# A change to a kernel

A Trainium2 kernel in Tile. Each change is traced through the code before it is run; then its result is given, and at the end why.

## The inputs

From the reference program:

~~~python
kernel_name = 'mk_gnn_resnorm_d4_gnn_r16_8f65f5'
~~~

The reference program's inputs, by name, type and shape:

~~~text
x: float32 [6250, 256]
src: int32 [106250]
dst: int32 [106250]
edge_type_16: int32 [106250]
edge_type_32: int32 [106250]
edge_weight1: float32 [106250, 1]
L0_gnn_W_l: float32 [256, 256]
L0_gnn_b_l: float32 [256]
L0_gnn_W_r: float32 [256, 256]
L0_gnn_gamma: float32 [256]
L0_gnn_beta: float32 [256]
L1_gnn_relvectors: float32 [16, 256]
L1_gnn_w_ih: float32 [768, 256]
L1_gnn_w_hh: float32 [768, 256]
L1_gnn_b_ih: float32 [768]
L1_gnn_b_hh: float32 [768]
L2_gnn_bases: float32 [8, 256, 256]
L2_gnn_w_comp: float32 [32, 8]
L3_gnn_W_qkv: float32 [256, 768]
L3_gnn_W_o: float32 [256, 256]
L3_gnn_ln1_g: float32 [256]
L3_gnn_ln1_b: float32 [256]
L3_gnn_W_i: float32 [256, 1024]
L3_gnn_W_out2: float32 [1024, 256]
L3_gnn_ln2_g: float32 [256]
L3_gnn_ln2_b: float32 [256]
~~~

## The kernel

This version passes the check below. Parts that the changes do not touch are left out, as marked.

~~~python
from contextlib import ExitStack
import numpy as np
import concourse.bass as bass
import concourse.tile as tile
from concourse import mybir
from concourse._compat import with_exitstack
F32 = mybir.dt.float32
F32R = mybir.dt.float32r
BF16 = mybir.dt.bfloat16
I32 = mybir.dt.int32
AF = mybir.ActivationFunctionType
ALU = mybir.AluOpType
# ... lines 13 to 16 left out
PSUM = bass.MemoryType.PSUM
DRAM = bass.MemoryType.DRAM
N, D, E = 6250, 256, 106250
NP = N + 128
K = 16
LB = 43
STEP = 128 * K - LB
G = -(-E // STEP)
NSORT = 1 << 17
OWN = K - 1
G0 = 5
# ... lines 28 to 35 stand in the diff
class _Gnn:
    def __init__(self, ctx, tc, a):
        self.ctx, self.tc, self.nc, self.a = ctx, tc, tc.nc, a
    def setup(self):
        nc, a = self.nc, self.a
        cp = self.cp = self.ctx.enter_context(self.tc.tile_pool(name="const", bufs=1))
        dp = self.ctx.enter_context(self.tc.tile_pool(name="dram", bufs=1, space=DRAM))
        self.t1 = dp.tile([N + G * 128, 2 * D], F32, name="t1")
        self.t2 = dp.tile([NP, D], F32, name="t2")
        self.kv = dp.tile([NP, 2 * D], F32, name="kv")
# ... lines 46 to 51 stand in the diff
        self.own_cf = dp.tile([G, 128, 8], F32, name="own_cf")
        xs = self.xstack = ExitStack()
        ep = self.ep = xs.enter_context(self.tc.tile_pool(name="early", bufs=1, side="right"))
# ... lines 55 to 59 left out
        ngi = self.ngi = cp.tile([128, G + 1], I32, name="ngi")
        nc.scalar.dma_start(ngi, _bc(a["ng"]))
        rel = self.rel0 = ep.tile([128, G0, K], F32, name="rel0")
        iof = self.iof = cp.tile([128, 128], F32, name="iof")
# ... lines 64 to 66 left out
        self.ident = cp.tile([128, 128], F32, name="ident")
# ... lines 68 to 71 left out
        raw = cp.tile([128, G + 1], F32, name="raw")
# ... lines 73 to 79 left out
        with self.tc.tile_pool(name="setup", bufs=1) as sp:
# ... lines 81 to 84 left out
        rows = self.rows = cp.tile([128, G], I32, name="rows")
        with self.tc.tile_pool(name="setup2", bufs=1) as sp:
# ... lines 87 to 90 left out
            nc.vector.tensor_tensor(rf, rf, df, ALU.subtract)
            nc.vector.tensor_tensor(rf, rf, self.msk, ALU.mult)
            nc.vector.tensor_tensor(rf, rf, df, ALU.add)
            nc.vector.tensor_copy(rows, rf)
        xs = self.stack1 = ExitStack()
        self.w1 = xs.enter_context(self.tc.tile_pool(name="w1", bufs=1))
        self.typ = self.w1.tile([128, G, K], F32, name="typ")
        xs = self.gstack = ExitStack()
        xp = xs.enter_context(self.tc.tile_pool(name="own", bufs=1))
        self.carried = xp.tile([128, G, K, 2], F32, name="carried")
        self.own = xp.tile([128, G, 2], F32, name="own")
# ... lines 102 to 108 stand in the diff
        self.ones = cp.tile([128, 1], F32, name="ones")
        nc.vector.memset(self.ones, 1.0)
# ... lines 111 to 114 left out
    def clear(self, g):
        nc = self.nc
        n = NP // G + 1
        r0 = g * n
        n = min(n, NP - r0)
        for t in (self.t1, self.t2, self.kv, self.xq):
            for c in range(0, t.shape[1], 2 * D):
                w = min(2 * D, t.shape[1] - c)
                nc.sync.dma_start(t[r0:r0 + n, c:c + w], self.z[0:n, 0:w])
        if g == 0:
            nc.sync.dma_start(self.a["out"][N:NP], self.z[:, 0:D])
    def node0(self, g):
        return self.nc.values_load(self.ngi[0:1, g:g + 1], engines=SP, min_val=0, max_val=N,
                                   skip_runtime_bounds_check_because=CHECKED)
    def gather(self, out, table, idx):
        return self.nc.gpsimd.indirect_dma_start(out=out, out_offset=None, in_=table,
                                                 in_offset=bass.IndirectOffsetOnAxis(ap=idx, axis=0))
    def norm_stats(self, pool, y, eps):
        nc = self.nc
        n = y.shape[0]
        st = pool.tile([128, 6], F32, name="st")[0:n]
        nc.vector.bn_stats(st, y)
        mv = pool.tile([128, 2], F32, name="mv")[0:n]
# ... lines 138 to 143 left out
    def eps(self, v):
        if self._eps is None:
            self._eps = {}
        if v not in self._eps:
            t = self.cp.tile([128, 1], F32, name=f"eps{len(self._eps)}")
            self.nc.vector.memset(t, v)
            self._eps[v] = t
        return self._eps[v]
    def layer0(self, background):
# ... lines 153 to 155 left out
        with ExitStack() as ctx:
            pool = lambda n, b, **k: ctx.enter_context(tc.tile_pool(name=n, bufs=b, **k))
            wp, sp, wk, sm = pool("l0w", 1), pool("l0s", 16), pool("l0k", 3), pool("l0m", 4)
# ... lines 159 to 171 left out
            st6 = wp.tile([128, 2, G, 6], F32, name="st6")
            weights = self.weights1(ps)
            c = 0
            for g in range(G):
# ... lines 176 to 183 left out
                for j in range(K):
                    t = ring[c % RING]
                    c += 1
                    if j < OWN or early:
                        self.gather(t[:, 0:D], a["x"], src[:, g, j:j + 1])
                        S = sp.tile([128, 128], F32, name="S")
# ... lines 190 to 202 left out
                            pv = ps.tile([128, 2], F32, name="po")
                        S = sp.tile([128, 128], F32, name="S")
# ... lines 205 to 217 left out
                pt = ps.tile([128, 2, 128], F32, name="pt")
# ... lines 219 to 222 left out
                po = ps.tile([128, D], F32, name="po")
# ... lines 224 to 236 left out
                on = wk.tile([128, D], F32, name="on")
                nc.scalar.activation(on, ob, AF.Copy, scale=ss)
                pu = ps.tile([128, 2, 128], F32, name="pt")
# ... lines 240 to 253 left out
            with tc.tile_pool(name="ownp", bufs=1) as op:
# ... lines 255 to 264 left out
            A, B = (self.w1.tile([128, 2], F32, name=n) for n in "AB")
# ... lines 266 to 284 left out
        pt = ps.tile([128, 2, 128], F32, name="pt")[0:G, 0]
# ... lines 286 to 289 left out
    def close_up(self, pp):
# ... lines 291 to 293 left out
        with self.tc.tile_pool(name="close", bufs=1, side="right") as sp:
# ... lines 295 to 297 left out
                def load(name, dt=I32, w=WD + 2):
                    v = tile_(name, dt, w)
                    nc.sync.dma_start(v, a[name][t, 0:n])
                    return v
# ... lines 302 to 315 left out
                sh, n1, m, P = tile_("sh"), tile_("n1", F32, WD + 1), tile_("m"), tile_("P")
# ... lines 317 to 350 left out
                def turned(out, v, add=None):
                    pt = pp.tile([128, 4, 128], F32, name="pt")[:, :, 0:n]
                    for j in range(4):
                        nc.tensor.transpose(pt[:, j], v[:, 128 * j:128 * j + 128], self.ident[0:n, 0:n])
                    out = out[:, GB * t:GB * t + n // 4].rearrange("p g (q j) -> p j g q", j=4)
                    pt = pt.rearrange("p j (g q) -> p j g q", q=4)
                    if add:
                        V.tensor_scalar(out, pt, add, None, ALU.add)
                    elif out.dtype == I32:
                        V.tensor_copy(out, pt)
                    else:
                        nc.scalar.copy(out, pt)
# ... lines 363 to 393 left out
        mv = pool.tile([128, 2, 2], F32, name="mvb")
        for h in range(2):
            nc.vector.bn_aggr(mv[:, h], st6[:, h, 0:g + 1].rearrange("p g t -> p (g t)"))
        half = 64.0 * (g + 1)
# ... lines 398 to 406 left out
    def activate(self):
# ... lines 408 to 414 left out
        with ExitStack() as ctx:
            pool = lambda n, b, **k: ctx.enter_context(tc.tile_pool(name=n, bufs=b, **k))
            wk, sm, ps = pool("l0k2", 3, reuse_waits="tile"), pool("l0m2", 6), pool("l0p2", 4, space=PSUM)
# ... lines 418 to 424 left out
            def turn(q):
                pt[q] = [ps.tile([128, 2, D], F32, name=f"pt{i}") for i in range(2)]
                for i in range(size(q)):
                    p = pt[q][i // 2][:, i % 2]
                    nc.tensor.matmul(p, self.ident, xs[q][:, i], start=True, stop=False)
                    for h in range(2):
                        nc.tensor.matmul(p[:, h * 128:(h + 1) * 128], rT[q][:, h, i], self.ident, start=False, stop=h == 1)
            def stats(q):
                mv[q] = sm.tile([128, B3, 2], F32, name="mvs")
                st = sm.tile([128, B3, 6], F32, name="st")
# ... lines 435 to 438 left out
            def root(q):
                nc.scalar.activation(mv[q][:, 0:size(q), 1], mv[q][:, 0:size(q), 1], AF.Sqrt, bias=self.eps(1e-5))
            def shift(q):
                n = size(q)
                nc.vector.reciprocal(mv[q][:, 0:n, 1], mv[q][:, 0:n, 1])
                nc.vector.scalar_tensor_tensor(mv[q][:, 0:n, 0], mv[q][:, 0:n, 0], -1.0, mv[q][:, 0:n, 1], ALU.mult, ALU.mult)
# ... lines 445 to 452 left out
                hl[q] = wk.tile([128, B3, 2, D], F32R, name="hl")
# ... lines 454 to 473 left out
        wp = self.w1
# ... lines 475 to 490 left out
                pr = ps.tile([128, D], F32, name="po")[0:16]
# ... lines 492 to 502 left out
        load = self.weights2()
# ... lines 504 to 531 left out
                S = sp.tile([128, 128], F32R, name="S")
# ... lines 533 to 549 left out
            def rows(g):
                nr = self.node0(g)
                hl = hls[g] = wk.tile([128, 2, D], F32, name="hl", bufs=3)
                ld = nc.sync.dma_start(hl.rearrange("p h d -> p (h d)"), self.t1[bass.ds(nr, 128), :])
                if g == 0:
                    after_rows(ld.ins)
                for _ in range(6):
                    yield
                h_ = wk.tile([128, D], F32, name="h_", bufs=3)
                nc.vector.tensor_tensor(h_, hl[:, 0], hl[:, 1], ALU.add)
                own[g] = nr, h_
# ... lines 561 to 570 left out
                pt = ps.tile([128, 4, 128], F32, name="pt")
# ... lines 572 to 575 left out
                T = wk.tile([128, 4, 128], F32, name="T")
# ... lines 577 to 609 left out
                st = sm.tile([128, 6], F32, name="st6")
                nc.vector.bn_stats(st, y)
                mv = sm.tile([128, 2], F32, name="mv")
# ... lines 613 to 642 left out
        st = self.stack2 = ExitStack()
        wp = st.enter_context(tc.tile_pool(name="w2", bufs=1, side="right"))
# ... lines 645 to 649 left out
        def load(pool):
            for b in range(8):
                self.split(pool, bases[:, :, b], a["bases"][b].rearrange("(h p) o -> p h o", p=128))
                yield
            for c in range(0, 3 * D, D):
                self.split(pool, Wqkv[:, :, :, c:c + D], a["Wqkv"].rearrange("(h p) o -> p h o", p=128)[:, :, c:c + D])
                yield
            nc.sync.dma_start(b2, _bc(a["ln2"][1:2]))
            wc = pool.tile([96, 8], F32, name="wc")
            for i in range(3):
                nc.sync.dma_start(wc[32 * i:32 * i + 32], a["wcomp"])
            for i in range(3):
                part = slice(32 * i, 32 * i + 32)
                nc.vector.tensor_copy(wc3[part], wc[part])
                for _ in range(i):
                    nc.vector.tensor_tensor(wc[part], wc[part], wc3[part], ALU.subtract)
                    nc.vector.tensor_copy(wc3[part], wc[part])
            yield
        return load
    def split(self, pool, out, src):
        nc = self.nc
        raw = pool.tile([128, 2, D], F32, name="raw", bufs=1)
        nc.sync.dma_start(raw, src)
        nc.scalar.copy(out[:, 0], raw)
        nc.vector.tensor_tensor(out[:, 1], raw, out[:, 0].bitcast(F32), ALU.subtract)
    def windows(self, pp):
# ... lines 676 to 678 left out
        with self.tc.tile_pool(name="winp", bufs=1) as sp:
# ... lines 680 to 683 left out
                pt = pp.tile([128, 4, 128], F32, name="pt").rearrange("p a b -> p (a b)")[:, 0:(g1 - g0) * K]
# ... lines 685 to 690 left out
    def layer2(self):
        nc, tc, a = self.nc, self.tc, self.a
        load = self.weights3()
        with ExitStack() as ctx:
# ... lines 695 to 710 left out
            def at(step, rank, f, *args):
                plan.setdefault(step, []).append((rank, f, args))
            class Group:
# ... lines 714 to 813 left out
                def combine(o, q):
                    if q == 0:
                        o.po = ps.tile([128, D], F32, name="po")
# ... lines 817 to 819 left out
                def stats(o, i):
                    if i == 0:
                        o.y = wk.tile([128, D], F32, name="y")
                        nc.vector.scalar_tensor_tensor(o.y, o.po, 0.0, o.x, ALU.max, ALU.add)
                        o.st = sm.tile([128, 6], F32, name="st")
                        nc.vector.bn_stats(o.st, o.y)
                    elif i == 1:
                        o.mv = sm.tile([128, 2], F32, name="mv")
# ... lines 828 to 830 left out
                def norm(o):
# ... lines 832 to 834 left out
                    o.xq = wk.tile([128, 4, D], F32, name="xq")
                    nc.scalar.activation(o.xq[:, 0], o.y, AF.Identity, bias=mv[:, 0:1], scale=mv[:, 1:2])
                def turn(o):
                    o.pt = ps.tile([128, 2, 128], F32, name="pt")
                    for h in range(2):
                        nc.tensor.transpose(o.pt[:, h], o.xq[:, 0, h * 128:(h + 1) * 128], self_.ident)
                    o.T = wk.tile([128, 2, 2, 128], F32R, name="T")
                    nc.scalar.copy(o.T[:, 0], o.pt)
                    nc.vector.tensor_tensor(o.xq[:, 1], o.xq[:, 0], b2, ALU.add)
                def turn_low(o):
                    nc.vector.tensor_tensor(o.T[:, 1], o.pt, o.T[:, 0].bitcast(F32), ALU.subtract)
                def project(o, i):
                    if i == 0:
                        o.pk = ps.tile([128, 2 * D], F32, name="pk")
                    for c in range(2 * i, 2 * i + 2):
                        h, i, j = small[c]
                        nc.tensor.matmul(o.pk, o.T[:, i, h], Wqkv[:, j, h, D:], start=c == 0, stop=c == 5)
                def query(o, i):
                    if i == 0:
                        o.pq = ps.tile([128, D], F32, name="pt")
                    for c in range(3 * i, 3 * i + 3):
                        h, i, j = small[c]
                        nc.tensor.matmul(o.pq, o.T[:, i, h], Wqkv[:, j, h, 0:D], start=c == 0, stop=c == 5)
                def store_kv(o):
                    kv = wk.tile([128, 2 * D], F32, name="kv")
                    nc.scalar.copy(kv, o.pk)
                    nc.sync.dma_start(self_.kv[bass.ds(o.row, 128), :], kv)
                    o.qh = o.xq[:, 2:4].bitcast(F32R)
                    nc.scalar.copy(o.qh[:, 0], o.pq)
                def store_xq(o):
                    nc.vector.tensor_tensor(o.qh[:, 1], o.pq, o.xq[:, 2], ALU.subtract)
                    nc.sync.dma_start(self_.xq[bass.ds(o.row, 128), :], o.xq.rearrange("p h d -> p (h d)"))
            self_ = self
# ... lines 868 to 874 stand in the diff
                    f(*args)
    def sort(self):
        nc, tc, a = self.nc, self.tc, self.a
        W = NSORT // 128
        with ExitStack() as ctx:
# ... lines 880 to 884 left out
            sp = ctx.enter_context(tc.tile_pool(name="sort", bufs=1, side="right"))
# ... lines 886 to 891 left out
            pi = sp.tile([128, 1], I32, name="pi")
# ... lines 893 to 899 left out
            turn = sp.tile([128, 7], F32, name="turn")
# ... lines 901 to 912 left out
            def transpose():
                for q in range(W // 512):
                    pt = pp.tile([128, 4, 128], F32, name="pt")
                    for i in range(4):
                        nc.tensor.transpose(pt[:, i], buf[cur][:, (4 * q + i) * 128:(4 * q + i + 1) * 128], self.ident)
                    nc.scalar.copy(buf[1 - cur][:, q * 512:(q + 1) * 512], pt.rearrange("p a b -> p (a b)"))
# ... lines 919 to 958 left out
    def by_source(self, buf, pp):
        nc, tc = self.nc, self.tc
        cp = self.cp
# ... lines 962 to 967 left out
        at = lambda off, ap: bass.AP(tensor=keys.tensor, offset=keys.offset + off, ap=ap)
        with tc.tile_pool(name="bysrc", bufs=1) as sp:
# ... lines 970 to 972 left out
            nk = sp.tile([128, G], I32, name="nk")
# ... lines 974 to 983 left out
            n3 = self.n3 = cp.tile([128, G + 1], F32, name="n3")
# ... lines 985 to 1003 left out
                pt = pp.tile([128, 4, 128], F32, name="pt")[0:G, 0]
# ... lines 1005 to 1023 left out
    def pickers(self, g, ps, wk):
        nc = self.nc
        sts = []
        for q in range(6):
# ... lines 1028 to 1031 left out
                        sts.append(wk.tile([128, 2, 4, 128], BF16, name="st", bufs=6))
# ... lines 1033 to 1036 left out
            if q > 1:
                st, n4 = sts[q - 2], min(4, K - 4 * (q - 2))
# ... lines 1039 to 1042 left out
                nc.sync.dma_start(self.pick[g * 4 + q - 2][:, :, 0:n4], st[:, :, 0:n4])
            yield
    def weights3(self):
        nc, tc, a = self.nc, self.tc, self.a
        self.stack3 = ExitStack()
        wp = self.stack3.enter_context(tc.tile_pool(name="l3w", bufs=1))
        def load():
            Wo = wp.tile([128, 2, D], F32, name="Wo")
            nc.sync.dma_start(Wo, a["Wo"].rearrange("(h p) o -> p h o", p=128))
            ln1 = wp.tile([128, 2, 2], F32, name="ln1")
            nc.sync.dma_start(ln1, a["ln1"])
# ... lines 1054 to 1063 stand in the diff
                yield
            steps, carry = [], []
            for i in range(2):
                steps.append(wp.tile([128, 8 * K + 1], F32, name=f"steps{i}"))
# ... lines 1068 to 1087 stand in the diff
            ctx.enter_context(tc.manual_schedule(engines=ORDERED | {mybir.EngineType.Pool}))
            plan = {}
            def at(step, rank, f, *args):
                plan.setdefault(step, []).append((rank, f, args))
            class Group:
                def __init__(o, g):
                    o.g, o.t, o.st, o.ST, o.S, o.vw, o.pq, o.pr = g, {}, {}, {}, {}, {}, {}, {}
                    s = K * g
                    for j in range(K):
                        at(s + j - AHEAD, 0, o.fetch, j)
                        at(s + j * 4 // 5 + 33, 3, o.add, j)
                    for q in range(NQ):
# ... lines 1100 to 1104 left out
                        at(s + (31, 34, 36, 37)[q], 4, o.scale, q)
# ... lines 1106 to 1112 left out
                    at(s + 25, 6, o.back)
                    at(s + 27, 1, o.weigh)
# ... lines 1115 to 1155 stand in the diff
                        o.row = nc.values_load(self_.n3i[0:1, g:g + 1], engines=SP, min_val=0, max_val=N,
                                               skip_runtime_bounds_check_because=CHECKED)
                        Q = wk.tile([128, 2, D], F32, name="Q", bufs=2)
                        nc.sync.dma_start(Q.rearrange("p h d -> p (h d)"), self_.xq[bass.ds(o.row, 128), 2 * D:])
                        o.Q = Q.bitcast(F32R)
                        o.s = wk.tile([128, 8, K], F32, name="s", bufs=3)
                    if j % 4 == 0:
                        o.t[q] = gp.tile([128, 4, 2, D], F32, name="t")
                    self_.gather(o.t[q][:, j % 4].rearrange("p h d -> p (h d)"), self_.kv[0:N], self_.idx3[:, g, j:j + 1])
                def sources(o, q):
# ... lines 1166 to 1172 stand in the diff
                    for j in range(p, min(p + 2, K)):
                        for h in range(2):
                            nc.tensor.matmul(pq[:, j - p], o.ST[j // 4][:, j % 4], o.Q[:, h], start=h == 0, stop=h == 1)
                def multiply(o, p):
# ... lines 1177 to 1180 left out
                    nc.vector.tensor_tensor(o.pr[q][:, i:i + n], o.pq.pop(p)[:, 0:n], o.t[q][:, i:i + n, 0], ALU.mult)
# ... lines 1182 to 1191 left out
                def scan(o):
                    st, s = steps[o.g % 2], o.s
# ... lines 1194 to 1197 left out
                def up(o):
                    pl = o.pl = ps.tile([128, 512], F32, name="pl")
# ... lines 1200 to 1212 left out
                def weigh(o):
# ... lines 1214 to 1220 left out
                    nc.vector.tensor_tensor(s, s, m, ALU.subtract)
                def exp(o):
                    nc.scalar.activation(o.s, o.s, AF.Exp, scale=1.0 / 32.0 ** 0.5)
                    o.weights(0)
                def weights(o, q):
                    n = size(q)
                    vw = o.vw[q] = wk.tile([128, 4, D + 8], F32, name="vw", bufs=3)
                    nc.scalar.copy(vw[:, 0:n, D:], o.s[:, :, 4 * q:4 * q + n].rearrange("p h j -> p j h"))
                def pick(o, q):
# ... lines 1230 to 1236 stand in the diff
                    if q:
                        o.weights(q)
# ... lines 1239 to 1241 left out
                    e.tensor_tensor(vw[:, 0:n, 0:D].rearrange("p j (h d) -> p j h d", h=8),
                                            o.t[q][:, 0:n, 1].rearrange("p j (h d) -> p j h d", h=8),
                                            w[:, :, :, None].to_broadcast([128, n, 8, 32]), ALU.mult)
                def add(o, j):
                    if j == 0:
                        o.pa = ps.tile([128, D + 8], F32, name="pa")
# ... lines 1248 to 1255 stand in the diff
                        nc.vector.reciprocal(o.dn, o.dn)
# ... lines 1257 to 1335 stand in the diff
    def note(self, col, v, op=ALU.max):
        self.nc.vector.tensor_reduce(self.bad[0:v.shape[0], col:col + 1], v, AX.XY if len(v.shape) == 3 else AX.X, ALU.max)
    def check_destinations(self):
        nc, tc = self.nc, self.tc
        W = NSORT // 128
        with tc.tile_pool(name="chk", bufs=1) as sp:
# ... lines 1342 to 1362 left out
            self.note(7, v)
    def check_sources(self):
        nc, tc = self.nc, self.tc
        with tc.tile_pool(name="chk3", bufs=1) as sp:
            c = sp.tile([128, G], F32, name="c")
            nc.vector.tensor_tensor(c, self.n3[:, 1:], self.n3[:, 0:G], ALU.subtract)
            nc.vector.tensor_scalar(c, c, 128.0, None, ALU.is_gt)
            self.note(8, c)
# ... lines 1371 to 1376 stand in the diff
            nc.vector.tensor_scalar(self.bad, self.bad, 0.0, None, ALU.max)
            pv = pp.tile([NBAD, 1], F32, name="pv")
            nc.tensor.matmul(pv, self.bad, self.ones, start=True, stop=True)
            col = sp.tile([NBAD, 1], F32, name="col")
            nc.vector.tensor_copy(col, pv)
            pr = pp.tile([1, NBAD], F32, name="pr")
            nc.tensor.transpose(pr, col, self.ident[0:NBAD, 0:NBAD])
            one = sp.tile([1, 1], F32, name="one")
            nc.vector.tensor_reduce(one, pr, AX.X, ALU.add)
            self.verdict_i = self.cp.tile([1, 1], I32, name="verdict")
            nc.vector.tensor_copy(self.verdict_i, one)
        return nc.values_load(self.verdict_i, min_val=0, max_val=1 << 20, skip_runtime_bounds_check_because="a count")
    def general(self):
# ... lines 1390 to 1395 left out
        with ExitStack() as ctx:
            pool = lambda n, b, **k: ctx.enter_context(tc.tile_pool(name=n, bufs=b, **k))
            wp, wk, ps = pool("gw", 1), pool("gk", 1), pool("gp", 1, space=PSUM)
            dp = pool("gd", 1, space=DRAM)
# ... lines 1400 to 1406 left out
            def load(name, src, shape, **k):
                t = wp.tile(shape, F32, name=name)
                nc.sync.dma_start(t, src)
                return t
# ... lines 1411 to 1416 left out
            def chunk(i, key):
# ... lines 1418 to 1423 left out
                pt = ps.tile([128, 128], F32, name="pt")
                nc.tensor.transpose(pt, kb, self.ident)
                M = wk.tile([128, 128], F32, name="M")
# ... lines 1427 to 1434 left out
                row = wk.tile([128, 1], I32, name="row")
# ... lines 1436 to 1459 left out
            def rows(name, table, i, n, w):
                t = wk.tile([128, w], F32, name=name)
                nc.sync.dma_start(t[0:n], table[bass.ds(i, n), :])
                return t
            def turned(name, v, n):
                w = v.shape[1] // 128
                t = wk.tile([128, w, 128], F32, name=name)
                for h in range(w):
                    pt = ps.tile([128, 128], F32, name="pt")
                    nc.tensor.transpose(pt[:, 0:n], v[0:n, h * 128:(h + 1) * 128], self.ident[0:n, 0:n])
                    nc.vector.tensor_copy(t[:, h, 0:n], pt[:, 0:n])
                return t
# ... lines 1472 to 1499 left out
                po = ps.tile([128, D], F32, name="po")
# ... lines 1501 to 1517 left out
                po = ps.tile([128, D], F32, name="po")
# ... lines 1519 to 1559 left out
                        po = ps.tile([128, D], F32, name="po")
# ... lines 1561 to 1594 left out
                po = ps.tile([128, D], F32, name="po")
# ... lines 1596 to 1603 left out
                    pc = ps.tile([128, D], F32, name="po")
# ... lines 1605 to 1624 left out
                    pt = ps.tile([128, 128], F32, name="pt")
# ... lines 1626 to 1645 left out
            def last(i, n):
                g = rows("g264", accs[D + 8], i, n, D + 8)
                x = rows("x", xs[2], i, n, D)
                d = wk.tile([128, 8], F32, name="s8")
                nc.vector.tensor_scalar(d[0:n], g[0:n, D:], 1e-30, None, ALU.max)
                nc.vector.reciprocal(d[0:n], d[0:n])
                o = wk.tile([128, D], F32, name="o")
                nc.vector.tensor_tensor(heads(o)[0:n], heads(g[:, 0:D])[0:n], d[0:n, :, None].to_broadcast([n, 8, 32]), ALU.mult)
                oT = turned("gT", o, n)
                po = ps.tile([128, D], F32, name="po")
                product(po, list(zip(two(oT), two(Wo))), n)
                p = wk.tile([128, D], F32, name="sq")
                nc.vector.tensor_tensor(p[0:n], po[0:n], x[0:n], ALU.add)
                norm(p, n, 1e-12)
                nc.vector.tensor_tensor(p[0:n], p[0:n], lns[0][0:n], ALU.mult)
                nc.vector.tensor_tensor(p[0:n], p[0:n], lns[1][0:n], ALU.add)
                pT = turned("xT", p, n)
                u = wk.tile([128, 1024], F32, name="u1024")
                for c in range(4):
                    pi = ps.tile([128, D], F32, name="po")
                    product(pi, [(pT[:, k], Wi[:, k, c * D:(c + 1) * D]) for k in range(2)], n)
                    nc.scalar.activation(u[0:n, c * D:(c + 1) * D], pi[0:n], AF.Gelu)
                uT = turned("zT", u, n)
                po = ps.tile([128, D], F32, name="po")
                product(po, list(zip(two(uT), two(Wu))), n)
                y = wk.tile([128, D], F32, name="y")
                nc.vector.tensor_tensor(y[0:n], po[0:n], p[0:n], ALU.add)
                norm(y, n, 1e-12)
                nc.vector.tensor_tensor(y[0:n], y[0:n], lns[2][0:n], ALU.mult)
                nc.vector.tensor_tensor(y[0:n], y[0:n], lns[3][0:n], ALU.add)
                nc.vector.tensor_tensor(y[0:n], y[0:n], x[0:n], ALU.add)
                norm(y, n, 1e-5)
                nc.sync.dma_start(a["out"][bass.ds(i, n), :], y[0:n])
# ... lines 1679 to 1746 left out
        at = STEP * np.arange(2 * GB)[:, None] + (0 if same else WQ) * np.arange(4)[None]
# ... lines 1748 to 1802 left out
~~~

## The check

Each version is built for the chip and then run in the instruction-level simulator with its race detector on. The run must end, and the outputs must be finite and agree with the reference within bounds. A version can fail by a data race, a semaphore race, a deadlock, NaN or inf, wrong values, a read of memory that it has not written, or a refusal by the build. The simulator fills memory that was never written with NaN and refuses most reads of bytes that still belong to an earlier tile. Tile gives a tile its slot at its first write; tiles of one tag take their slots in the order in which the code first writes them, while other ready work may be reordered; a deadlock over slots is found when the kernel is built.

## Change 1, to the kernel above

~~~diff
--- before.py
+++ after.py
@@ -28,8 +28,11 @@
 GB = -(-G // 2)
 WQ = 128 * K // 4
 WD = WQ + LB + 128
-NBAD = 10
+NBAD = 11
+RB = 250
+RH = RB // 2
 BIG = 1.0e30
+READY = [min(G - 1, (RB * (b + 1) + 30) * E // (N * STEP)) for b in range(N // RB)]
 CHECKED = "clamped or a node number"
 def _bc(ap, p=128):
     return bass.AP(tensor=ap.tensor, offset=ap.offset, ap=[[0, p]] + [list(s) for s in ap.ap[1:]])
@@ -46,6 +49,7 @@
         self.xq = dp.tile([NP, 4 * D], F32, name="xq")
         self.lanes = dp.tile([G, 4, 128], F32, name="lanes")
         self.pick = dp.tile([G * 4, 128, 2, 4, 128], BF16, name="pick")
+        self.att = dp.tile([NP, D], F32, name="att")
         self.keys = dp.tile([1, LB + NSORT], F32, name="keys")
         self.types = dp.tile([4 * G, WQ], BF16, name="types")
         self.own_types = dp.tile([G, 128], BF16, name="own_types")
@@ -102,7 +106,7 @@
         self.xp = xs.enter_context(self.tc.tile_pool(name="xp", bufs=4))
         self.residuals = {}
         self.xg = xs.enter_context(self.tc.tile_pool(name="xg", bufs=1)).tile([128, G, D], F32, name="xg")
-        self.z = cp.tile([128, 2 * D], F32, name="z")
+        self.z = xp.tile([128, 2 * D], F32, name="z")
         nc.vector.memset(self.z, 0.0)
         self.bad = cp.tile([128, NBAD], F32, name="bad")
         nc.vector.memset(self.bad, 0.0)
@@ -868,7 +872,7 @@
             terms = [(h, b, i, j) for i, js in ((0, (0, 1)), (1, (0,))) for h in range(2) for b in range(8) for j in js]
             small = [(h, i, j) for i, j in ((0, 0), (0, 1), (1, 0)) for h in range(2)]
             groups = [Group(g) for g in range(G)]
-            for i in range(8):
+            for i in range(6):
                 at(OWN * (4 + i) + 11, 9, next, load, None)
             for step in sorted(plan):
                 for _, f, args in sorted(plan[step], key=lambda e: e[0]):
@@ -1054,10 +1058,6 @@
             g2 = wp.tile([128, D], F32, name="g2")
             nc.sync.dma_start(g2, _bc(a["ln2"][0:1]))
             yield
-            Wi = wp.tile([128, 2, 1024], F32, name="Wi")
-            for h in range(2):
-                nc.sync.dma_start(Wi[:, h], a["Wi"][128 * h:128 * h + 128])
-                yield
             Wu = wp.tile([128, 8, D], F32, name="Wu")
             for h in range(0, 8, 4):
                 nc.sync.dma_start(Wu[:, h:h + 4], a["Wu"].rearrange("(h p) o -> p h o", p=128)[:, h:h + 4])
@@ -1068,20 +1068,20 @@
                 nc.vector.memset(steps[i][:, 8 * K:], -BIG)
                 carry.append(wp.tile([8, 2, 128], F32, name=f"carry{i}"))
                 nc.vector.memset(carry[i], -BIG)
-            self.w3 = Wo, Wi, Wu, ln1, g2, steps, carry
+            self.w3 = Wo, Wu, ln1, g2, steps, carry
             yield
         return load()
     def layer3(self):
         nc, tc, a = self.nc, self.tc, self.a
         NQ = -(-K // 4)
-        AHEAD = 8
+        AHEAD = 6
         self.eps(1e-12)
         with ExitStack() as ctx:
             pool = lambda n, b, **k: ctx.enter_context(tc.tile_pool(name=n, bufs=b, reuse_waits="tile", **k))
             wk, sm, nk = pool("l3k", 2), pool("l3m", 3), pool("l3n", 2)
-            gp = pool("l3g", 11)
+            gp = pool("l3g", 10)
             ps = pool("l3p", 1, space=PSUM)
-            Wo, Wi, Wu, ln1, g2, steps, carry = self.w3
+            Wo, Wu, ln1, g2, steps, carry = self.w3
             flat = lambda v: v.rearrange("p h j -> p (h j)")
             heads = lambda v: v.rearrange("p (h d) -> p h d", h=8)
             size = lambda q: min(4, K - 4 * q)
@@ -1115,41 +1115,7 @@
                     at(s + 28, 6, o.exp)
                     for i in range(3):
                         at(s + 47 + i // 2, (2, 4.5, 1)[i], o.divide, i)
-                    at(s + 50, 4, o.turn_att)
-                    at(s + 52, 4, o.project)
-                    left = G - 1 - g
-                    e = s + K * left
-                    last = lambda n, *v: e + v[left] if left < len(v) else s + n
-                    at(last(54, 53), 0, o.residual)
-                    st = last(56, 53)
-                    for i in range(2):
-                        at(st, 2 + i, o.stats, i)
-                    at(last(60, 54), 7, o.root, 1e-12)
-                    ce = last(64, 55)
-                    at(ce, 4.5, o.center, 0)
-                    at(ce + 1, 1, o.center, 1)
-                    at(last(66, 57), 4, o.turn_pre)
-                    wi, n = last(69, 59, 55), 4 if left < 2 else 2
-                    for c in range(0, 8, n):
-                        at(wi + c, 4, o.widen, c, n)
-                    na = last(75, 66, 60)
-                    for c in range(9):
-                        at(na + (c // 2 if left < 2 else c), 4, o.narrow, c)
-                    st = last(87, 72, 66, 52)
-                    for i in range(2):
-                        at(st, 3 * i, o.stats, i)
-                    at(last(92, 73, 73, 54), 7, o.root, 1e-12)
-                    se = last(99, 75, 75, 59, 49)
-                    for i in range(3):
-                        at(se, 2 + 1.5 * i, o.second, i)
-                    st = last(102, 76, 76, 60, 51)
-                    for i in range(2):
-                        at(st, 2.5 + i, o.stats, i)
-                    at(last(108, 77, 77, 73, 54), 7, o.root, 1e-5)
-                    sh = last(112, 78, 78, 75, 58)
-                    for i in range(2):
-                        at(sh, 2.5 + 1.5 * i, o.shift, i)
-                    at(last(114, 79, 79, 76, 60), 6, o.store)
+                    at(s + 49, 1, o.store)
                 def fetch(o, j):
                     g, q = o.g, j // 4
                     if j == 0:
@@ -1166,7 +1132,7 @@
                     o.st[q] = wk.tile([128, 4, 128], BF16, name="st", bufs=3)
                     nc.sync.dma_start(o.st[q][:, 0:size(q)], self_.pick[o.g * 4 + q][:, 1, 0:size(q)])
                 def turn(o, q):
-                    o.ST[q] = wk.tile([128, 4, 128], F32R, name="ST", bufs=4)
+                    o.ST[q] = wk.tile([128, 4, 128], F32R, name="ST", bufs=3)
                     nc.scalar.copy(o.ST[q][:, 0:size(q)], o.st[q][:, 0:size(q)])
                 def query(o, p):
                     pq = o.pq[p] = ps.tile([128, 2, D], F32, name="pq", bufs=3)
@@ -1230,7 +1196,7 @@
                     o.st[q] = wk.tile([128, 4, 128], BF16, name="sb", bufs=3)
                     nc.sync.dma_start(o.st[q][:, 0:size(q)], self_.pick[o.g * 4 + q][:, 0, 0:size(q)])
                 def spread(o, q):
-                    o.S[q] = wk.tile([128, 4, 128], F32, name="S", bufs=4)
+                    o.S[q] = wk.tile([128, 4, 128], F32, name="S", bufs=3)
                     nc.scalar.copy(o.S[q][:, 0:size(q)], o.st[q][:, 0:size(q)])
                 def scale(o, q):
                     n = size(q)
@@ -1248,8 +1214,6 @@
                     nc.tensor.matmul(o.pa, o.S[j // 4][:, j % 4], o.vw[j // 4][:, j % 4], start=j == 0, stop=j == K - 1)
                 def divide(o, i):
                     if i == 0:
-                        o.x = nk.tile([128, D], F32, name="x")
-                        nc.sync.dma_start(o.x, self_.xq[bass.ds(o.row, 128), 0:D])
                         o.dn = sm.tile([128, 8], F32, name="dn")
                         nc.vector.tensor_scalar(o.dn, o.pa[:, D:], 1e-30, None, ALU.max)
                     elif i == 1:
@@ -1257,79 +1221,148 @@
                     else:
                         o.att = nk.tile([128, D], F32, name="att")
                         nc.vector.tensor_tensor(heads(o.att), heads(o.pa[:, 0:D]), o.dn[:, :, None].to_broadcast([128, 8, 32]), ALU.mult)
+                def store(o):
+                    nc.sync.dma_start(self_.att[bass.ds(o.row, 128), :], o.att)
+            class Block:
+                def __init__(o, b):
+                    o.b = b
+                    ready = [K * g + 49 for g in READY]
+                    pace = K * G / len(READY)
+                    t = max(ready[b], round(pace * b + max(r - pace * i for i, r in enumerate(ready[:-2]))))
+                    ending = b > len(READY) - 3
+                    if b == len(READY) - 1:
+                        t = ready[b]
+                    turn = lambda t: t if ending else t + (12 - t) % K
+                    at(t, 0, o.load)
+                    at(t + 3, 4, o.turn_att)
+                    for i in range(4):
+                        at(t + 4 + i, 4, o.project, i)
+                    at(t + 9, 3, o.residual)
+                    for i in range(2):
+                        at(t + 10 + i, 3, o.stats, i)
+                    t = turn(t + 12)
+                    at(t, 7, o.root, 1e-12)
+                    at(t + 4, 4, o.shift)
+                    at(t + 4, 7, o.center)
+                    at(t + 6, 4, o.turn_pre)
+                    at(t + 8, 4, o.split)
+                    for i in range(12):
+                        at(t + 9 + i, 4, o.widen, i)
+                    for i in range(2):
+                        for c in range(9):
+                            at(t + 18 + 9 * i + c, 4, o.narrow, i, c)
+                    at(t + 35, 7, o.copy)
+                    for i in range(2):
+                        at(t + 37 + i, 3, o.stats, i)
+                    t = turn(t + 39)
+                    at(t, 7, o.root, 1e-12)
+                    at(t + 4, 4, o.shift)
+                    at(t + 4, 7, o.center)
+                    for i in range(2):
+                        at(t + 6 + i, 3, o.second, i)
+                    for i in range(2):
+                        at(t + 8 + i, 3, o.stats, i)
+                    t = turn(t + 10)
+                    at(t, 7, o.root, 1e-5)
+                    at(t + 4, 4, o.shift)
+                    at(t + 4, 7, o.center)
+                    at(t + 5, 6, o.store)
+                def rows(o, table):
+                    return table[RB * o.b:RB * o.b + RB].rearrange("(i p) d -> p i d", i=2)
+                def load(o):
+                    o.att = nk.tile([RH, 2, D], F32, name="rows", bufs=1)
+                    nc.sync.dma_start(o.att, o.rows(self_.att))
+                    o.x = nk.tile([RH, 2, D], F32, name="x", bufs=1)
+                    nc.sync.dma_start(o.x, o.rows(self_.xq[:, 0:D]))
+                def turned(o, v):
+                    pt = ps.tile([128, 2, RB], F32, name="pt")
+                    for h in range(2):
+                        for i in range(2):
+                            nc.tensor.transpose(pt[:, h, i * RH:i * RH + RH], v[:, i, h * 128:(h + 1) * 128], self_.ident[0:RH, 0:RH])
+                    return pt
                 def turn_att(o):
-                    pt = ps.tile([128, 2, 128], F32, name="pt")
-                    for h in range(2):
-                        nc.tensor.transpose(pt[:, h], o.att[:, h * 128:(h + 1) * 128], self_.ident)
-                    o.T = nk.tile([128, 2, 128], F32, name="T")
-                    nc.scalar.copy(o.T, pt)
-                def project(o):
-                    o.po = ps.tile([128, D], F32, name="pt")
-                    for h in range(2):
-                        nc.tensor.matmul(o.po, o.T[:, h], Wo[:, h], start=h == 0, stop=h == 1)
+                    o.T = nk.tile([128, 2, RB], F32, name="T", bufs=1)
+                    nc.scalar.copy(o.T, o.turned(o.att))
+                def project(o, c):
+                    i, h = c // 2, c % 2
+                    if c == 0:
+                        o.po = ps.tile([128, 2, D], F32, name="pt")[0:RH]
+                    nc.tensor.matmul(o.po[:, i], o.T[:, h, i * RH:i * RH + RH], Wo[:, h], start=h == 0, stop=h == 1)
                 def residual(o):
-                    o.y = nk.tile([128, D], F32, name="y")
+                    o.y = nk.tile([RH, 2, D], F32, name="y", bufs=1)
                     nc.vector.tensor_tensor(o.y, o.po, o.x, ALU.add)
                 def stats(o, i):
                     if i == 0:
-                        o.six = sm.tile([128, 6], F32, name="st6")
-                        nc.vector.bn_stats(o.six, o.y)
+                        o.six = sm.tile([RH, 2, 6], F32, name="st6")
+                        o.mv = sm.tile([RH, 2, 2], F32, name="mv", bufs=8)
+                    nc.vector.bn_stats(o.six[:, i], o.y[:, i])
+                    nc.vector.bn_aggr(o.mv[:, i], o.six[:, i])
+                def root(o, e):
+                    nc.scalar.activation(o.mv[:, :, 1], o.mv[:, :, 1], AF.Sqrt, bias=self_.eps(e)[0:RH])
+                def shift(o):
+                    m, r = o.mv[:, :, 0], o.mv[:, :, 1]
+                    nc.vector.reciprocal(r, r)
+                    nc.vector.scalar_tensor_tensor(m, m, -1.0, r, ALU.mult, ALU.mult)
+                def center(o):
+                    for i in range(2):
+                        nc.scalar.activation(o.y[:, i], o.y[:, i], AF.Identity, bias=o.mv[:, i, 0:1], scale=o.mv[:, i, 1:2])
+                def turn_pre(o):
+                    o.pre = nk.tile([128, 2, RB], F32, name="pre", bufs=1)
+                    o.hl = nk.tile([128, 2, 2, RB], F32R, name="hl", bufs=1)
+                    pt = o.turned(o.y)
+                    for h in range(2):
+                        nc.scalar.activation(o.pre[:, h], pt[:, h], AF.Identity, bias=ln1[:, h, 1:2], scale=ln1[:, h, 0:1])
+                    nc.scalar.copy(o.hl[:, 0], o.pre)
+                def split(o):
+                    nc.vector.tensor_tensor(o.hl[:, 1], o.pre, o.hl[:, 0].bitcast(F32), ALU.subtract)
+                def widen(o, n):
+                    c, n = n // 3 * 2, n % 3
+                    if c + n == 0:
+                        o.u = nk.tile([128, 8, RB], F32, name="u", bufs=1)
+                    if n == 0:
+                        o.pi = ps.tile([128, 2, RB], F32, name="pi")
+                    for k in range(4 * n, 4 * n + 4):
+                        i, (h, j, l) = c + k // 6, small[k % 6]
+                        nc.tensor.matmul(o.pi[:, k // 6], Wi[:, j, h, i * 128:(i + 1) * 128], o.hl[:, l, h],
+                                         start=k % 6 == 0, stop=k % 6 == 5)
+                    if n == 2:
+                        nc.scalar.activation(o.u[:, c:c + 2], o.pi, AF.Gelu)
+                def narrow(o, i, c):
+                    if i + c == 0:
+                        o.pu = ps.tile([128, 2, D], F32, name="pu")[0:RH]
+                    half = slice(i * RH, i * RH + RH)
+                    if c < 8:
+                        return nc.tensor.matmul(o.pu[:, i], o.u[:, c, half], Wu[:, c], start=c == 0, stop=False)
+                    for h in range(2):
+                        nc.tensor.matmul(o.pu[:, i, h * 128:(h + 1) * 128], o.pre[:, h, half], self_.ident, start=False, stop=h == 1)
+                def copy(o):
+                    o.y = nk.tile([RH, 2, D], F32, name="y2")
+                    nc.scalar.copy(o.y, o.pu)
+                    o.x = nk.tile([RH, 2, D], F32, name="xb")
+                    nc.sync.dma_start(o.x, o.rows(self_.xq[:, D:2 * D]))
+                def second(o, i):
+                    if i == 0:
+                        nc.vector.tensor_tensor(o.y, o.y, g2[0:RH, None, :].to_broadcast([RH, 2, D]), ALU.mult)
                     else:
-                        o.mv = sm.tile([128, 2], F32, name="mv", bufs=8)
-                        nc.vector.bn_aggr(o.mv, o.six)
-                def root(o, e):
-                    nc.scalar.activation(o.mv[:, 1:2], o.mv[:, 1:2], AF.Sqrt, bias=self_.eps(e))
-                def center(o, i):
-                    if i == 0:
-                        return nc.vector.reciprocal(o.mv[:, 1:2], o.mv[:, 1:2])
-                    nc.vector.tensor_scalar(o.y, o.y, o.mv[:, 0:1], o.mv[:, 1:2], ALU.subtract, ALU.mult)
-                def turn_pre(o):
-                    pre = o.pre = nk.tile([128, 2, 128], F32, name="pre")
-                    pt = ps.tile([128, 512], F32, name="pl")[:, 0:256].rearrange("p (h n) -> p h n", h=2)
-                    for h in range(2):
-                        nc.tensor.transpose(pt[:, h], o.y[:, h * 128:(h + 1) * 128], self_.ident)
-                    for h in range(2):
-                        nc.scalar.activation(pre[:, h], pt[:, h], AF.Identity, bias=ln1[:, h, 1:2], scale=ln1[:, h, 0:1])
-                def widen(o, c, n):
-                    if c == 0:
-                        o.u = nk.tile([128, 8, 128], F32, name="u")
-                    if n == 2:
-                        pi = ps.tile([128, 2, 128], F32, name="pi")
-                    else:
-                        pi = ps.tile([128, 2, D], F32, name="pq", bufs=3).rearrange("p i (j n) -> p (i j) n", j=2)
-                    for i in range(n):
-                        for h in range(2):
-                            nc.tensor.matmul(pi[:, i], Wi[:, h, (c + i) * 128:(c + i + 1) * 128], o.pre[:, h],
-                                             start=h == 0, stop=h == 1)
-                    nc.scalar.activation(o.u[:, c:c + n], pi, AF.Gelu)
-                def narrow(o, c):
-                    if c == 0:
-                        o.po = ps.tile([128, D], F32, name="pu")
-                    if c < 8:
-                        return nc.tensor.matmul(o.po, o.u[:, c], Wu[:, c], start=c == 0, stop=False)
-                    for h in range(2):
-                        nc.tensor.matmul(o.po[:, h * 128:(h + 1) * 128], o.pre[:, h], self_.ident, start=False, stop=h == 1)
-                    o.y = nk.tile([128, D], F32, name="y2", bufs=3)
-                    nc.scalar.copy(o.y, o.po)
-                    o.x = nk.tile([128, D], F32, name="xb")
-                    nc.sync.dma_start(o.x, self_.xq[bass.ds(o.row, 128), D:2 * D])
-                def second(o, i):
-                    v, mv = o.y, o.mv
-                    if i == 0:
-                        nc.vector.scalar_tensor_tensor(v, v, mv[:, 0:1], g2, ALU.subtract, ALU.mult)
-                    elif i == 1:
-                        nc.vector.reciprocal(mv[:, 1:2], mv[:, 1:2])
-                    else:
-                        nc.vector.scalar_tensor_tensor(v, v, mv[:, 1:2], o.x, ALU.mult, ALU.add)
-                def shift(o, i):
-                    if i == 0:
-                        return nc.vector.reciprocal(o.mv[:, 1:2], o.mv[:, 1:2])
-                    nc.vector.scalar_tensor_tensor(o.mv[:, 0:1], o.mv[:, 0:1], -1.0, o.mv[:, 1:2], ALU.mult, ALU.mult)
+                        nc.vector.tensor_tensor(o.y, o.y, o.x, ALU.add)
                 def store(o):
-                    nc.scalar.activation(o.y, o.y, AF.Identity, bias=o.mv[:, 0:1], scale=o.mv[:, 1:2])
-                    nc.sync.dma_start(a["out"][bass.ds(o.row, 128), :], o.y)
+                    nc.sync.dma_start(o.rows(a["out"]), o.y)
+            wp = pool("l3v", 1)
+            Wi = wp.tile([128, 2, 2, 1024], F32R, name="Wi")
+            raw = nk.tile([128, 8, RB], F32, name="u", bufs=1).rearrange("p c n -> p (c n)")[:, 0:512]
+            def load(i):
+                nc.sync.dma_start(raw, a["Wi"][128 * (i // 2):128 * (i // 2) + 128, i % 2 * 512:i % 2 * 512 + 512])
+            def split(i):
+                at = lambda j: Wi[:, j, i // 2, i % 2 * 512:i % 2 * 512 + 512]
+                nc.scalar.copy(at(0), raw)
+                nc.vector.tensor_tensor(at(1), raw, at(0).bitcast(F32), ALU.subtract)
+            for i in range(4):
+                at(40 + 8 * i, 0, load, i)
+                at(46 + 8 * i, 4, split, i)
+            small = [(h, i, j) for i, j in ((0, 0), (0, 1), (1, 0)) for h in range(2)]
             self_ = self
             groups = [Group(g) for g in range(G)]
+            blocks = [Block(b) for b in range(len(READY))]
             for step in sorted(plan):
                 for _, f, args in sorted(plan[step], key=lambda e: e[0]):
                     f(*args)
@@ -1371,6 +1404,9 @@
             l = sp.tile([1, G], F32, name="l")
             nc.vector.tensor_scalar(l, self.rel3[0:1, :, 0], 0.0, None, ALU.is_equal)
             self.note(9, l)
+            for b, g in enumerate(READY):
+                nc.vector.tensor_scalar(l[:, b:b + 1], self.n3[0:1, g + 1:g + 2], float(RB * (b + 1)), None, ALU.is_lt)
+            self.note(10, l[:, 0:len(READY)])
     def verdict(self):
         nc, tc = self.nc, self.tc
         with tc.tile_pool(name="ver", bufs=1) as sp, tc.tile_pool(name="verp", bufs=1, space=PSUM) as pp:
~~~

### Trace

1. Hunks in order.
 - Constants: NBAD 10 to 11; new RB=250, RH=125, READY (25 entries).
 - setup: new DRAM tile `att` [NP, D]; `z` moves from `cp` to the pool `xp` ("own").
 - layer2: `next, load` is scheduled 6 times instead of 8.
 - weights3: Wi and its two yields go; `w3` loses Wi.
 - layer3 head: AHEAD 8 to 6, gather pool 11 to 10.
 - Group: everything after `divide` is replaced by one store to `att`; ST and S go to 3 bufs; the `x` load leaves `divide`.
 - New class Block: 25 blocks of 250 rows, with tags rows, x, T, y, pre, hl, u (all bufs=1), y2 and xb (2), and PSUM tags pt, pi, pu (pool bufs 1).
 - Wi is loaded in pieces through tag `u` and split into F32R halves.
 - check_sources: column 10 tests READY.

2. Constants by hand. STEP = 2048-43 = 2005. G = ceil(106250/2005) = 53. E/N = 17. READY[b] = min(52, (250(b+1)+30)*17 // 2005). b=0: 4760//2005 = 2. b=22: 98260//2005 = 49. b=23: 102510//2005 = 51. b=24: 106760//2005 = 53, clipped to 52. Column 10 of `bad` fits NBAD=11, and `l` has 53 columns for 25 tests.

3. `z`: local `xp` is assigned before the moved line, so the name exists. `clear` reads `self.z`. Whether every `clear` precedes the closing of `gstack` lies in left-out lines, so no finding rests on it.

4. Weight generator. Wi had two yields, one per half, and both go with it. The count falls from 8 to 6, which agrees. The unpacking `Wo, Wu, ln1, g2, steps, carry` matches the new tuple.

5. Wi staging. `raw` takes [128, 8, 250] under tag `u`, viewed as its first 512 of 2000 elements. Loads fall at steps 40, 48, 56, 64 and splits at 46, 54, 62, 70. Block 0 starts no earlier than 81, so every piece of Wi is written before `widen` reads it and `raw` is finished before `u` is needed. This place closes.

6. PE operands and banks. `turned` writes [128, 2, 250] fp32 = 2000 bytes; `pi` is also 2000 bytes, and `po` and `pu` are 2048. Each fits one 2 KiB bank, the limit the Trainium skill's PSUM page gives for a matmul output. Groups i=0 and i=1 of `pu` use disjoint columns and run one after the other, so the second start flag clears bits of a finished sum only. `widen`: k = 0..11, k//6 picks the column half, and each half gets 6 matmuls with start at k%6==0. That is sound.

7. Block times. pace = 16*53/25 = 33.92. `ready[i] - pace*i` is 81 at i=0 and 833-746.24 = 86.76 at i=22, the largest of i=0..22. Block 22: t = 833. Block 23: max(865, round(780.16+86.76)=867) = 867. Block 24: t = ready = 16*52+49 = 881. `ending` holds for 23 and 24.

8. Is `att` complete when a block loads it? The load is `at(t, 0, o.load)`; the group's store is `at(s + 49, 1, o.store)`. For block 24, t = 881, and group 52 stores at 832+49 = 881. The loop runs `sorted(plan[step], key=lambda e: e[0])`, so rank 0 goes first: the load is issued before group 52's store, and a dependence taken from program order makes it a WAR, not a RAW. Group 52 starts near node 104260/17 = 6132; group 51 starts near 6015 and its 128 rows end near 6143. Rows from about 6143 to 6249 are therefore unwritten when read. `clear` does not touch `att`. The read would return NaN if the kernel ran.

9. The same question for block 22: it also loads at 833, the step in which group 49 stores. Its rows end at 5749, and group 49 starts near 98245/17 = 5779, so group 48 suffices. Block 23 loads at 867, after group 51's store at 865. Only block 24 is short.

10. Single-slot tags in the steady state. Take phase start t2. `pre` is written at t2+6 and last read by `narrow` c=8, i=1 at t2+35. The next block's t2 is at least 32 later, so its `pre` comes at t2+38. `u` is written from t2+11 and read to t2+34; the next comes at t2+43. These fit, but only because blocks stand two turns apart.

11. The tail, where that spacing shrinks. Block 22: turn(845) = 845+15 = 860; `turn_pre` 866, `widen` 869..880, `narrow` 878..895, copy 895. Block 23: t2 = 879; `turn_pre` 885, `widen` 888..899, `narrow` 897..914, copy 914. Block 24: t2 = 893; `turn_pre` 899, `widen` 902..913, `narrow` from 911.
 Does the one slot of `pre` allow block 23's write at 885? Block 22 still reads its `pre` at 886 and 895 (`o.pre[:, h, half]`, c == 8). So ACT's write of pre(23) waits for PE's matmuls at 895.

12. Can PE reach 895 first? At 888 PE has `widen` of block 23, which reads `o.hl[:, l, h]`. ACT writes that at 885 by `nc.scalar.copy(o.hl[:, 0], o.pre)`, after pre(23). With PE held to code order, PE at 888 waits for ACT at 885, and ACT at 885 waits for PE at 895. That is a cycle.

13. Independent confirmations. `u`: gelu of block 23 first writes u at 890, while u(22) is read until 894; the next `pi` at 891 needs that gelu's release. `pu`: narrow(24) at 911 wants the one `pu` slot, but copy(23) comes at 914 and needs narrow(23) matmuls that stand behind it on PE. Each closes a loop of its own.

14. Are engines held to code order here? `tc.manual_schedule(engines=ORDERED | {mybir.EngineType.Pool})` says the listed engines are; ORDERED's definition is left out. The replaced code kept PE slots apart in code order: its last two groups used `pu` at 60..64 and 66..70, and `pre` never exceeded its two slots. That suits PE being in the set, without proving it. Were PE free, narrow(22) could be hoisted and step 8 would be met instead.

15. Weighing. Two faults: slot cycles over `pre`, `u` and `pu` among blocks 22 to 24, and block 24's early load of `att`. The first is met at build time and so precedes any NaN. The second is certain on any schedule that runs, but needs the build to finish. The forecast is a deadlock over slots, with NaN from the unwritten rows as the alternative if PE is not held to code order.

Verdict before the run: it deadlocks (chance of passing: 4 in 100).

### Result

The version deadlocked.

~~~text
DeadlockException: Deadlock detected!
Tile xb_54936 (needed by I-54937, InstDMACopy from kernel.py::1342) is waiting for a slot of tag 'xb' (without tag= or offset=, a tile's tag is its name) of pool 'l3n' (bufs=2); all of that tag's slots are held by xb_54751, xb_54884.
Tile pt_54684 (needed by I-54685, InstMatmult from kernel.py::1290) is waiting for a slot of tag 'pt' (without tag= or offset=, a tile's tag is its name) of pool 'l3p' (bufs=1); all of that tag's slots are held by pt_54676.
Tile pre_54674 (needed by I-54681, InstActivation from kernel.py::1314) is waiting for a slot of tag 'pre' (without tag= or offset=, a tile's tag is its name) of pool 'l3n' (bufs=1); all of that tag's slots are held by pre_54517.
If the tiles on a line above must be live at the same time, raise bufs= for their tag or give some of them another tag.
  line 1835, in kernel: with tile.TileContext(nc) as tc:
~~~

## Trying a fix

Steps 11 and 12 found it: `pre_54674` is block 23's at 885, `pre_54517` block 22's, held until 895; `pt_54684` is block 24's `project` at 885. Steps 8 and 9 give the load rank. Cure: the last blocks keep the 32-step distance, since `pu` has no spare bank.

~~~diff
--- before.py
+++ after.py
@@ -1231,8 +1231,6 @@
                     t = max(ready[b], round(pace * b + max(r - pace * i for i, r in enumerate(ready[:-2]))))
                     ending = b > len(READY) - 3
-                    if b == len(READY) - 1:
-                        t = ready[b]
                     turn = lambda t: t if ending else t + (12 - t) % K
-                    at(t, 0, o.load)
+                    at(t, 2, o.load)
                     at(t + 3, 4, o.turn_att)
                     for i in range(4):
@@ -1241,5 +1239,5 @@
                     for i in range(2):
                         at(t + 10 + i, 3, o.stats, i)
-                    t = turn(t + 12)
+                    t += 12 + -t % K
                     at(t, 7, o.root, 1e-12)
                     at(t + 4, 4, o.shift)
~~~

Blocks 22, 23 and 24 now turn at 860, 892 and 924. `pre` is released at 895 and 927 and rewritten at 898 and 930; `pu` and `u` follow later still. Block 24 loads at 901, after the last group's store at 881, and block 22 loads behind group 49's store. No space is added. Races or values behind the deadlock remain untested, along with left-out lines. Chance of passing: 82 in 100.

The patched version passed the check.

The message shows the cycle over `pre` and `pt`. With `t = ready[b]` removed and `t += 12 + -t % K` put in, the version passes. The patch also removes the loops of step 13, so the pass does not separate them; it was not run on a chip. The patch cures the fault for the check and gives up overlap: block 23 turns 13 steps later, block 24 loads 20 later. By step 13, a second `pre` slot alone would not suffice. `at(t, 2, o.load)` was not tested alone; the later load already cures step 8's fault.

## Why change 1 failed

The rule comes from the section on the check and the message: a tile waits for a slot of its tag, and the build detects the cycle. Before the change pool `l3n` gave `pre` and `u` two slots each, and the last groups' own step tables kept their uses within those two slots. In the change only the distance between blocks protected the single slots, and `ending` shortened it after a block that was not shortened. `t = ready[b]` brought block 24 forward as well, so that its `project` stands on PE at 885, ahead of the reads that would release `pre`.

On a chip. The build stops while the instructions are being ordered, so no program exists and nothing reaches a chip.

The trace in hindsight. Steps 11 and 12 decided it: `pre` of block 23 is written at 885 while block 22 reads its own until 895.

The cycle of step 12 holds, but PE does not get as far as 888. It stops at 885 already, at block 24's `project`, for the `pt` slot that block 23's `turn_pre` holds; step 12 missed that slot.

Step 13's loops over `u` and `pu` recount correctly but are not run. Step 14 rested on `ORDERED`, left out; the reported cycle fits PE held to code order.

Step 8's second fault, block 24's `load` at 881 with rank 0 before the `store` with rank 1, is not run.

To carry over. When a pipelined schedule is compressed for its last stages, recount every tag whose slots can run out, in SBUF and PSUM, over all stages that overlap, compressed or not. A first write that comes before the last read of the tile in its slot is only a wait as long as that read can run without it. It is a deadlock when that read stands, on an engine held to code order, behind an instruction that depends on the waiting write.
